# A change to a kernel

A Trainium2 kernel in raw Bass. Each change is traced through the code before it is run; then its result is given, and at the end why.

## The kernel

This version passes the check below. Parts that the changes do not touch are left out, as marked.

~~~python
from collections import namedtuple
from contextlib import ExitStack
import numpy as np
import concourse.bass as bass
from concourse import mybir
F32 = mybir.dt.float32
F32R = mybir.dt.float32r
U32 = mybir.dt.uint32
ALU = mybir.AluOpType
ACT = mybir.ActivationFunctionType
AX = mybir.AxisListType
P = 128
B, S, D = 8, 512, 128
H, HD = 16, 8
QT = S // P
NT = B * QT
G, J = 4, 4
NG = B * G
KV = 4
E, HID = 8, 512
HT = HID // P
V1 = HD + 1
NBLK = NT + E
EPS = 1e-5
SCALE = float(1.0 / np.sqrt(HD))
MROW = 32
PAIRS = J // 2
KSLOT = PAIRS * S
TILE = 64
ROWS = 4 * HD
IMAGE = ROWS + 2
VCOLS = G * QT * J * V1
VSLOTS = 3
RING = 4
EXPS = 3
HALF = S // 2
AHEAD = 2
def wait(eng, sem, value):
    if isinstance(value, int) and value <= 0:
        return
    eng.wait_ge(sem, value)
def batches(eng, body):
    for b in range(B):
        body(b)
def cols(tile, start, n):
    return tile[:, bass.ds(start, n)]
class Core:
    pass
def sems(ctx, nc, tag, names):
    handles, fields, values = [], [], []
    for entry in names.split():
        name, _, n = entry.partition(":")
        new = [nc.alloc_semaphore(name=f"{tag}_{name}{i}") for i in range(int(n or 1))]
        handles += new
        fields.append(name)
        values.append(new if n else new[0])
    def clear():
        nc.clear_and_free_semaphores(handles)
        nc.all_engine_barrier()
    ctx.callback(clear)
    return namedtuple("Sems", fields)(*values)
def inverse_root(eng, link, c, value, out):
    half, odd = c.root[:, 0:QT], c.root[:, QT:2 * QT]
    link(eng.tensor_scalar(half, value, EPS, None, ALU.add))
    link(eng.tensor_tensor(out, half, c.minus_half[:, :], ALU.pow))
    link(eng.tensor_tensor(odd, out, out, ALU.mult))
    link(eng.tensor_tensor(odd, odd, half, ALU.mult))
    link(eng.tensor_scalar(odd, odd, -0.5, 1.5, ALU.mult, ALU.add))
    link(eng.tensor_tensor(out, out, odd, ALU.mult))
def chain(eng, sem):
    count = [0]
    def link(ins):
        count[0] += 1
        ins.then_inc(sem, 1)
        eng.wait_ge(sem, count[0])
    return link
def by_token(x):
    return x.rearrange("p (t d) -> p t d", t=QT)
def each(x):
    return x.rearrange("p (t o) -> p t o", o=1).broadcast_to((P, QT, D))
def setup(nc, c, a):
    with ExitStack() as ctx:
        s = sems(ctx, nc, "set", "swapped spread zero")
        block = ctx.enter_context(nc.Block())
        @block.sync
        def _(sp):
            def load_x(b):
                sp.dma_start(cols(c.X, b * S, S).rearrange("p (t d) -> p t d", t=QT),
                             a["x"][b].rearrange("(t p) d -> p t d", p=P)).then_inc(c.x_loaded[b], 16)
            loads = [
                (c.ln[:, 0:1], a["ln1_w"].rearrange("(p o) -> p o", o=1)),
                (c.ln[:, 1:2], a["ln1_b"].rearrange("(p o) -> p o", o=1)),
                (c.ln[:, 2:3], a["ln2_w"].rearrange("(p o) -> p o", o=1)),
                (c.ln[:, 3:4], a["ln2_b"].rearrange("(p o) -> p o", o=1)),
                (c.wqk[:, :], a["w_qk"]), (c.wv_ffn[:, :], a["w_v_ffn"]),
            ]
            c.first_loads = len(loads)
            load_x(0)
            for dst, src in loads:
                sp.dma_start(dst, src).then_inc(c.weights, 16)
            for b in range(1, B):
                load_x(b)
        @block.gpsimd
        def _(pool):
            nc.gpsimd.memset(c.ident[:, :], 0.0)
            nc.gpsimd.memset(c.upper[:, :], 1.0)
            nc.gpsimd.memset(c.minus_half[:, :], -0.5)
            nc.gpsimd.memset(c.ones[:, :], 1.0).then_inc(s.spread, 1)
            pool.wait_ge(s.spread, 1)
            nc.gpsimd.affine_select(out=c.ident[:, :], in_=c.ident[:, :], compare_op=ALU.not_equal, fill=1.0,
                                    base=0, pattern=[[-1, P]], channel_multiplier=1)
            nc.gpsimd.affine_select(out=c.upper[:, :], in_=c.upper[:, :], compare_op=ALU.is_gt, fill=0.0,
                                    base=0, pattern=[[1, P]], channel_multiplier=-1)
            nc.gpsimd.iota(c.blocks_i[:, :], pattern=[[1, NBLK]], base=0, channel_multiplier=0)
            nc.gpsimd.iota(c.thresh_i[:, :], pattern=[[P, NT]], base=0, channel_multiplier=0)
            nc.gpsimd.iota(c.down_i[:, :], pattern=[[-1, E]], base=E, channel_multiplier=0).then_inc(s.spread, 1)
            nc.gpsimd.memset(c.K[:, :].bitcast(F32), -1.0)
            nc.gpsimd.memset(c.V[:, :], 1.0)
        @block.scalar
        def _(act):
            act.wait_ge(s.zero, 1)
            act.dma_start(c.q_scratch[:, :, ROWS:IMAGE, :].rearrange("g t r n -> (g t) (r n)"),
                          c.zero[:, :].rearrange("p (o d) -> p o d", o=1).broadcast_to((P, 2 * NG * 2 * KSLOT // P // D, D)))\
                .then_inc(c.zeroed, 16)
            nc.scalar.activation(c.warm[:, :], c.zero[:, 0:1], ACT.Sqrt)
        @block.vector
        def _(dve):
            nc.vector.memset(c.zero[:, :], 0.0).then_inc(s.zero, 1)
            nc.vector.memset(c.reset[:, :], 1.0).then_inc(s.swapped, 1)
            nc.vector.memset(c.Q[:, :].bitcast(F32), 0.0)
            nc.vector.memset(c.bank[7], 0.0)
            dve.wait_ge(s.swapped, 1)
            nc.vector.memset(c.reset[:, :].rearrange("p (e t) -> p e t", e=E)[:, :, 0:1], 0.0)
            dve.wait_ge(s.spread, 2)
            nc.vector.tensor_copy(c.blocks[:, :], c.blocks_i[:, :])
            nc.vector.tensor_copy(c.thresh[:, :], c.thresh_i[:, :])
            nc.vector.tensor_copy(c.down[:, :], c.down_i[:, :])
def late_loads(sp, c, a):
    loads = [
        (c.wproj[:, :], a["w_proj"]), (c.gate_w[:, :], a["gate_w"]),
        (c.gate_b[:, :], a["gate_b"].rearrange("(o e) -> o e", o=1).broadcast_to((P, E))),
    ]
    assert len(loads) == c.late_loads
    for dst, src in loads:
        sp.dma_start(dst, src).then_inc(c.late, 16)
def later_loads(c, a):
    def rows(i):
        return c.sorted_x.rearrange("(p r) d -> p r d", p=P)[:, E * i:E * (i + 1), :]
    zeros = c.zero[:, :].rearrange("p (o d) -> p o d", o=1).broadcast_to((P, E, D))
    loads = [(c.w1[:, e * HID:(e + 1) * HID], a["w1"][e]) for e in range(E)]
    loads += [(cols(c.w2, e * HID, HID).rearrange("p (k n) -> p k n", k=HT), a["w2"][e].rearrange("(k p) n -> p k n", p=P))
# ... lines 152 to 159 left out
def gather_outputs(pool, c, b, gathered):
    for t in range(QT * b, QT * (b + 1)):
        pool.indirect_dma_start(
            c.N[:, t * D:(t + 1) * D], None,
            c.sorted_y[:, :], bass.IndirectOffsetOnAxis(ap=c.pos[:, t:t + 1], axis=0)).then_inc(gathered, 16)
def combine(dve, c, s, b, gathered, count):
    dve.wait_ge(gathered, count)
    n, y, x = (cols(v, b * S, S) for v in (c.N, c.Y, c.X))
    c.nc.vector.tensor_tensor(n, n, y, ALU.add).then_inc(s.summed, 1)
    dve.wait_ge(s.summed, b + 1)
    c.nc.vector.scalar_tensor_tensor(out=x, in0=n, scalar=0.5, in1=x, op0=ALU.mult, op1=ALU.add)\
        .then_inc(s.combined, 1)
Turn = namedtuple("Turn", "first end engine done")
CONSUMER = {"max": "dve", "rows": "dve", "out": "dve", "gate": "dve", "z": "act", "q": "act", "qs": "act", "k": "act",
            "ks": "act", "v": "act", "a": "act", "proj": "act", "n": "act"}
class Plan:
    def __init__(self, kinds):
        self.kinds = kinds
        self.last = G * len(kinds)
        self.turns, self.release = {}, []
        self.done = {"dve": 0, "act": 0}
# ... lines 181 to 185 left out
        for n in range(-4, 0):
            self.both(n)
        for n in range(self.last):
            for kt in range(QT):
                if n + AHEAD < self.last:
                    self.put([("max", n + AHEAD, kt, j) for j in range(J)])
                self.group(n, kt)
        for n in range(self.last, self.last + 6):
            self.both(n)
    def ffn(self, b):
        return self.kinds[b]
    def has(self, b):
        return 0 <= b < len(self.kinds)
    def put(self, names):
        for i, name in enumerate(names):
            width = 1 + (i == len(names) - 1 and len(names) % 2)
            engine = CONSUMER[name[0]]
            first = len(self.release)
            self.done[engine] += width
            self.turns[name] = Turn(first, first + width, engine, self.done[engine])
            self.release += [(engine, self.done[engine])] * width
    def maxima(self, n):
        for qt in range(QT):
            self.put([("max", n, qt, j) for j in range(J)])
    def slot(self, n, kt):
        names = []
        r = n % G
        if r == 3 and self.has((n - 7) // G):
            names += [("a" if kt == 0 else "proj", (n - 7) // G)]
        if r == 1 and self.has((n - 9) // G) and self.ffn((n - 9) // G):
            names += [("n" if kt == 0 else "gate", (n - 9) // G)]
        if r == 0 and self.has((n + 8) // G):
            names += [("z" if kt == 0 else "q", (n + 8) // G)]
        if r == 1 and self.has((n + 7) // G) and not self.ffn((n + 7) // G):
            names += [("qs" if kt == 0 else "k", (n + 7) // G)]
        if r == 2 and self.has((n + 6) // G):
            b = (n + 6) // G
            names += [("v" if kt else "k" if self.ffn(b) else "ks", b)]
        return names
    def group(self, n, kt):
        names = []
        if kt == 0 and 1 <= n + 1 < self.last:
            names += [("rows", n + 1)]
        if kt == 2 and 1 <= n <= self.last:
            names += [("out", n - 1)]
        if kt in (0, 2):
            names += self.slot(n, kt)
        self.groups[n, kt] = names
        self.put(names)
    def both(self, n):
        self.group(n, 0)
        self.group(n, 2)
def stream(nc, c, a, label, kinds):
    plan = Plan(kinds)
    turns, last = plan.turns, plan.last
    nb = len(kinds)
    first_ffn = kinds.index(True)
    gathers = label > 0
    with ExitStack() as ctx:
        s = sems(ctx, nc, f"s{label}", "filled freed evacuated first max_hi split recip max_rows:4 q_loaded:4 k_loaded:4 "
                 "scores probs pv out_copied links dve_links first_stored:2 var_ready std_ready normed renormed stats:2 moments:2 added combined roped hi lo:2 "
                 "stored:2 gathered:8")
        block = ctx.enter_context(nc.Block())
        ring, scp = c.bank[0:RING], c.bank[RING:RING + EXPS]
# ... lines 250 to 253 left out
        full, hi, lo = ([v[:, i * S:(i + 1) * S] for i in range(2)] for v in (c.full, c.hi, c.lo))
        def tokens(tile, b):
            return cols(tile, b % B * S, S)
        def parts(j):
            r = TILE * (j % 2)
            return slice(r, r + TILE)
        def mcol(n, j, qt):
            return 16 * (n % 2) + 8 * (j % 2) + 4 * (j // 2) + qt
        def filled(eng, *name):
            eng.wait_ge(s.filled, turns[name].end)
        def released(eng, *name):
            t = turns[name]
            eng.wait_ge(s.freed if t.engine == "dve" else s.evacuated, t.done)
        def stored(eng, i, b):
            size = (64, 32)[i]
            if b == 1:
                eng.wait_ge(s.first_stored[i], size)
            wait(eng, s.stored[i], size * (b - 1))
        def store(eng, i, b, done):
            at = b % B * G
            for part, src in enumerate((hi[i], lo[i])):
                for copy in range(2 - i):
                    r = HD * ((2 - i) * part + copy)
                    eng.dma_start((c.q_scratch, c.k_scratch)[i][at:at + G, :, r:r + HD, :].rearrange("g t d n -> (g t) (d n)"),
                                  src).then_inc(done, 16)
        def combine_batch(eng, link, done, b):
            n, y, x = tokens(c.N, b), tokens(c.Y, b), tokens(c.X, b)
            link(eng.tensor_tensor(n, n, y, ALU.add))
            link(eng.tensor_scalar(n, n, 0.5, None, ALU.mult))
            done(eng.tensor_tensor(x, x, n, ALU.add))
        def norm_batch(eng, link, b, root):
            r, both = c.rstd[:, 0:QT], c.rstd[:, QT:2 * QT]
            mean, var = c.moments[:, 0, :, 0], c.moments[:, 0, :, 1]
            x, y, n = by_token(tokens(c.X, b)), by_token(tokens(c.Y, b)), by_token(c.normed[:, :])
            root(var, r)
            link(eng.tensor_tensor(n, x, each(mean), ALU.subtract))
            if plan.ffn(b):
                link(eng.tensor_tensor(y, n, each(r), ALU.mult))
                link(eng.tensor_tensor(both, r, r, ALU.mult))
                link(eng.tensor_tensor(both, both, var, ALU.mult))
                root(both, r)
                eng.tensor_tensor(n, y, each(r), ALU.mult).then_inc(s.normed, 1)
            else:
                eng.tensor_tensor(n, n, each(r), ALU.mult).then_inc(s.normed, 1)
        def rotate_batch(eng, link, i):
            link(eng.tensor_tensor(full[i], full[i], c.cos[:, :], ALU.mult))
            link(eng.tensor_tensor(c.swap[:, :], c.swap[:, :], c.sin[:, :], ALU.mult))
            eng.tensor_tensor(full[i], full[i], c.swap[:, :], ALU.add).then_inc(s.roped, 1)
        def whole_ready(eng, i, b):
            if plan.ffn(b):
                released(eng, "k" if i else "q", b)
            else:
                eng.wait_ge(s.hi, 2 * b + i + 1)
        @block.sync
        def _(sp):
            def load_q(n):
                if n >= 4:
                    sp.wait_ge(s.scores, QT * J * (n - 3))
                if n % G == 0:
                    stored(sp, 0, n // G + 1)
                g = n % G
                for tile in range(2):
                    sp.dma_start(c.Q[TILE * tile:TILE * tile + IMAGE, g * KSLOT:(g + 1) * KSLOT].bitcast(F32),
                                 c.q_scratch[n % NG, tile, :, :]).then_inc(s.q_loaded[g], 16)
            def load_k(n):
                if n % G == 0:
                    stored(sp, 1, n // G + 1)
                g = n % G
                for tile in range(2):
                    src = c.k_scratch[n % NG, tile, :, :].rearrange("(o r) n -> o r n", o=1).broadcast_to((2, 2 * HD, KSLOT))
                    sp.dma_start(c.K[TILE * tile:TILE * tile + ROWS, g * KSLOT:(g + 1) * KSLOT].bitcast(F32), src)\
                        .then_inc(s.k_loaded[g], 16)
            def rows_of_max(n):
                g = n % G
                if n:
                    released(sp, "rows", n)
                else:
                    sp.wait_ge(s.first, 2)
                for tile in range(2):
                    r = TILE * tile + ROWS
                    sp.dma_start(c.Q[r:r + 2, g * KSLOT:(g + 1) * KSLOT].bitcast(F32).rearrange("i (a n) -> i a n", n=P),
                                 c.maxT[16 * tile:16 * tile + 16, n % 2 * P:(n % 2 + 1) * P].bitcast(F32))\
                        .then_inc(s.max_rows[g], 16)
            later = later_loads(c, a) if label == 0 else []
            if label == 0:
                sp.wait_ge(c.zeroed, 16)
            for i in range(2):
                whole_ready(sp, i, 0)
                sp.wait_ge(s.lo[i], 1)
                store(sp, i, 0, s.first_stored[i])
            for n in range(-3, last):
                if n + 3 < last:
                    load_q(n + 3)
                    load_k(n + 3)
                if n >= -1 and n + 1 < last:
                    rows_of_max(n + 1)
                if n == 0 and label == 0:
                    late_loads(sp, c, a)
                if n >= 1 and later:
                    dst, src = later.pop(0)
                    sp.dma_start(dst, src).then_inc(c.rest, 16)
            for g in range(G):
                sp.wait_ge(s.max_rows[g], 32 * nb)
            if label == 0:
                sp.wait_ge(c.rest, 16 * len(later_loads(c, a)))
        @block.gpsimd
        def _(pool):
            link = chain(pool, s.links)
            r = c.rstd[:, 0:QT]
            def combine_outputs(b):
                pool.wait_ge(s.gathered[b], 16 * QT)
                combine_batch(nc.gpsimd, link, lambda ins: ins.then_inc(s.combined, 1), b)
            def norm(b):
                pool.wait_ge(s.moments[0], b + 1)
                pool.wait_ge(s.normed, b)
                filled(pool, "z", b - 1)
                norm_batch(nc.gpsimd, link, b, lambda value, out: inverse_root(nc.gpsimd, link, c, value, out))
                pool.wait_ge(s.normed, b + 1)
            def norm_again(f):
                i = f - first_ffn
                pool.wait_ge(s.moments[1], i + 1)
                mean, var = c.moments[:, 1, :, 0], c.moments[:, 1, :, 1]
                y, n = by_token(tokens(c.Y, f)), by_token(tokens(c.N, f))
                inverse_root(pool, link, c, var, r)
                link(nc.gpsimd.tensor_tensor(n, y, each(mean), ALU.subtract))
                nc.gpsimd.tensor_tensor(n, n, each(r), ALU.mult).then_inc(s.renormed, 1)
                pool.wait_ge(s.renormed, i + 1)
            def rotate(i, b):
                released(pool, "ks" if i else "qs", b)
                rotate_batch(nc.gpsimd, link, i)
            def low_part(i, b):
                whole_ready(pool, i, b)
                stored(pool, i, b)
                nc.gpsimd.tensor_tensor(lo[i].bitcast(F32R), full[i], hi[i], ALU.subtract).then_inc(s.lo[i], 1)
                pool.wait_ge(s.lo[i], b + 1)
                store(pool, i, b, s.stored[i])
            def add(f):
                released(pool, "proj", f)
                res = tokens(c.Y if plan.ffn(f) else c.X, f)
                nc.gpsimd.tensor_tensor(res, res, c.added[:, :], ALU.add).then_inc(s.added, 1)
                pool.wait_ge(s.added, f + 1)
            for n in range(-11, last + 6):
                k = n % G
                if k == 0 and plan.has((n - 8) // G) and plan.ffn((n - 8) // G):
                    norm_again((n - 8) // G)
                if k == 1:
                    b = (n + 7) // G
                    if b and plan.has(b) and plan.ffn(b):
                        low_part(0, b)
                    elif b and plan.has(b):
                        rotate(0, b)
                    if gathers and 0 <= (n + 11) // G < B:
                        gather_outputs(pool, c, (n + 11) // G, s.gathered[(n + 11) // G])
                if k == 2:
                    b = (n + 6) // G
                    if b and plan.has(b) and plan.ffn(b):
                        low_part(1, b)
                    elif b and plan.has(b):
                        low_part(0, b)
                        rotate(1, b)
                    if gathers and 0 < (n + 10) // G < B:
                        combine_outputs((n + 10) // G)
                if k == 3:
                    b = (n + 5) // G
                    if b and plan.has(b) and not plan.ffn(b):
                        low_part(1, b)
                    if (n + 9) // G and plan.has((n + 9) // G):
                        norm((n + 9) // G)
                    if plan.has((n - 7) // G):
                        add((n - 7) // G)
        @block.tensor
        def _(pe):
            def bank_for(*name):
                t = turns[name]
                for u in range(t.first, t.end):
                    if u >= RING:
                        engine, done = plan.release[u - RING]
                        pe.wait_ge(s.freed if engine == "dve" else s.evacuated, done)
                return ring[t.first % RING]
            def fill(ins, *name):
                t = turns[name]
                ins.then_inc(s.filled, t.end - t.first)
            def max_score(n, qt, j):
                bank = bank_for("max", n, qt, j)
                fill(nc.tensor.matmul(bank, q4[parts(j), n % G, j // 2, qt * P:(qt + 1) * P],
                                      k4[parts(j), n % G, j // 2, :], start=True, stop=True), "max", n, qt, j)
            def turn_max(n):
                pe.wait_ge(s.split, n + 1)
                bank = bank_for("rows", n) if n else outp
                ins = nc.tensor.transpose(bank[0:32, 0:P], c.split[:, 32 * (n % 2):32 * (n % 2) + 32].bitcast(F32), c.ident[:, :])
                if n:
                    fill(ins, "rows", n)
                else:
                    ins.then_inc(s.first, 1)
            def score(n, kt, j):
                x = (n * QT + kt) * J + (j ^ 1)
                wait(pe, s.probs, x - EXPS + 1)
                nc.tensor.matmul(scp[x % EXPS][:, :], k4[parts(j), n % G, j // 2, kt * P:(kt + 1) * P],
                                 q4[parts(j), n % G, j // 2, :], start=True, stop=True).then_inc(s.scores, 1)
            def weigh(n, kt, half):
                if half == 0:
# ... lines 455 to 465 left out
            def turn_out(n):
                bank = bank_for("out", n)
                pe.wait_ge(s.out_copied, n + 1)
                for t in range(QT):
                    ins = nc.tensor.transpose(bank[:, t * P:(t + 1) * P], c.outT[:, t * P:(t + 1) * P], c.ident[:, :])
                fill(ins, "out", n)
            def turn_normed(b):
                bank = bank_for("z", b)
                pe.wait_ge(s.normed, b + 1)
                for t in range(QT):
                    ins = nc.tensor.transpose(bank[:, t * P:(t + 1) * P], c.normed[:, t * P:(t + 1) * P], c.ident[:, :])
                fill(ins, "z", b)
            def project(kind, b):
                if kind in ("q", "k"):
                    w = c.wqk if plan.ffn(b) else c.wqk_mid
                else:
                    w = c.wqk_rot
                i = kind[0] == "k"
                bank = bank_for(kind, b)
                released(pe, "z", b)
                fill(nc.tensor.matmul(bank, w[:, i * D:(i + 1) * D], c.zT[:, :], start=True, stop=True), kind, b)
            def project_v(b):
                wv, nv = (c.wv_ffn, D) if plan.ffn(b) else (c.wv, KV * HD)
                bank = bank_for("v", b)
                released(pe, "z", b)
                for t in range(QT):
                    ins = nc.tensor.matmul(bank[:, t * nv:(t + 1) * nv], c.zT[:, t * P:(t + 1) * P], wv[:, :],
                                           start=True, stop=True)
                fill(ins, "v", b)
            def turn_attended(f):
                bank = bank_for("a", f)
                released(pe, "out", G * f + G - 1)
                n = tokens(c.N, f)
                for t in range(QT):
                    ins = nc.tensor.transpose(bank[:, t * P:(t + 1) * P], n[:, t * P:(t + 1) * P], c.ident[:, :])
                fill(ins, "a", f)
            def project_out(f):
                bank = bank_for("proj", f)
                released(pe, "a", f)
                if label == 0 and f == 0:
                    pe.wait_ge(c.late, 16 * c.late_loads)
                weight = c.wproj if plan.ffn(f) else c.wo
                for t in range(QT):
                    ins = nc.tensor.matmul(bank[:, t * P:(t + 1) * P], c.turned[:, t * P:(t + 1) * P], weight[:, :],
                                           start=True, stop=True)
                fill(ins, "proj", f)
            def turn_renormed(f):
                bank = bank_for("n", f)
                pe.wait_ge(s.renormed, f - first_ffn + 1)
                n = tokens(c.N, f)
                for t in range(QT):
                    ins = nc.tensor.transpose(bank[:, t * P:(t + 1) * P], n[:, t * P:(t + 1) * P], c.ident[:, :])
                fill(ins, "n", f)
            def gate(f):
                bank = bank_for("gate", f)
                released(pe, "n", f)
                for t in range(QT):
                    ins = nc.tensor.matmul(bank[:, t * E:(t + 1) * E], c.turned[:, t * P:(t + 1) * P], c.gate_w[:, :],
                                           start=True, stop=True)
                fill(ins, "gate", f)
            def group(n, kt):
                for kind, i in plan.groups.get((n, kt), ()):
# ... lines 528 to 541 left out
                    elif kind == "gate":
                        gate(i)
                    else:
                        project(kind, i)
            def all_maxima(n):
                pe.wait_ge(s.q_loaded[n], 32)
                pe.wait_ge(s.k_loaded[n], 32)
                for qt in range(QT):
                    for j in range(J):
                        max_score(n, qt, j)
            def step(n, kt):
                m = n + AHEAD
                if kt == 0:
                    pe.wait_ge(s.max_rows[n % G], 32 * (n // G + 1))
                    if m < last:
                        pe.wait_ge(s.q_loaded[m % G], 32 * (m // G + 1))
                        pe.wait_ge(s.k_loaded[m % G], 32 * (m // G + 1))
                for half in range(2):
                    for i, j in enumerate((2 * half + 1, 2 * half)):
                        if half == 1:
                            score(n, kt, j)
                        if m < last:
                            max_score(m, kt, 2 * half + i)
                        if half == 0:
# ... lines 566 to 579 left out
            for n in range(-4, 0):
                group(n, 0)
                group(n, 2)
            for n in range(last):
                for kt in range(QT):
                    step(n, kt)
            for half in range(2):
                weigh(last - 1, QT - 1, half)
            for n in range(last, last + 6):
                group(n, 0)
                group(n, 2)
        @block.scalar
        def _(act):
            def evacuated(ins, *name):
                t = turns[name]
                ins.then_inc(s.evacuated, t.end - t.first)
            def copy_out(n):
                act.wait_ge(s.pv, 4 * n + 4)
                if n:
                    filled(act, "out", n - 1)
                nc.scalar.activation(c.outT[:, :], outp[:, :], ACT.Copy).then_inc(s.out_copied, 1)
            def copy_z(b, bank):
                if b:
                    filled(act, "v", b - 1)
                if plan.ffn(b):
                    ins = nc.scalar.activation(c.zT[:, :], bank, ACT.Identity, bias=c.ln[:, 1:2], scale=c.ln[:, 0:1])
                else:
                    ins = nc.scalar.activation(c.zT[:, :], bank, ACT.Copy)
                evacuated(ins, "z", b)
            def copy_qk(kind, b, bank):
                i = int(kind[0] == "k")
                if len(kind) > 1:
                    wait(act, s.roped, 2 * b + i)
                    evacuated(nc.scalar.activation(c.swap[:, :], bank, ACT.Copy), kind, b)
                    return
                stored(act, i, b)
                ins = nc.scalar.activation(full[i], bank, ACT.Copy)
                if plan.ffn(b):
                    ins = nc.scalar.activation(hi[i].bitcast(F32R), bank, ACT.Copy)
                evacuated(ins, kind, b)
            def high_part(i, b):
                act.wait_ge(s.roped, 2 * b + i + 1)
                nc.scalar.activation(hi[i].bitcast(F32R), full[i], ACT.Copy).then_inc(s.hi, 1)
            def copy_v(b, bank):
                v = cols(c.V, b % VSLOTS * VCOLS, VCOLS)
                if plan.ffn(b):
                    ins = nc.scalar.activation(v.rearrange("p (h e) -> p h e", e=V1)[:, :, 0:HD],
                                               bank.rearrange("p (h d) -> p h d", d=HD), ACT.Copy)
                else:
                    h = QT * G
                    ins = nc.scalar.activation(v.rearrange("p (h j e) -> p h j e", h=h, j=J)[:, :, :, 0:HD],
                                               bank[:, 0:h * HD].rearrange("p (h j d) -> p h j d", h=h, j=1)
                                               .broadcast_to((P, h, J, HD)), ACT.Copy)
                evacuated(ins, "v", b)
            def copy_attended(f, bank):
                if f:
                    filled(act, "gate" if plan.ffn(f - 1) else "proj", f - 1)
                evacuated(nc.scalar.activation(c.turned[:, :], bank, ACT.Copy), "a", f)
            def copy_added(f, bank):
                wait(act, s.added, f)
                evacuated(nc.scalar.activation(c.added[:, :], bank, ACT.Copy), "proj", f)
            def copy_renormed(f, bank):
                evacuated(nc.scalar.activation(c.turned[:, :], bank, ACT.Identity, bias=c.ln[:, 3:4],
                                               scale=c.ln[:, 2:3]), "n", f)
            def group(n, kt):
# ... lines 645 to 648 left out
                for kind, i in plan.groups.get((n, kt), ()):
# ... lines 650 to 661 left out
                    elif kind == "n":
                        copy_renormed(i, bank)
                    else:
                        copy_qk(kind, i, bank)
            if label == 0:
# ... lines 667 to 676 left out
            for n in range(-4, 0):
                group(n, 0)
                group(n, 2)
            for n in range(last):
                for kt in range(QT):
                    wait(act, s.pv, QT * n + kt - 3)
                    for j in range(J):
                        x = (n * QT + kt) * J + j
                        act.wait_ge(s.scores, x + 1)
                        nc.scalar.activation(prob[:, kt, j ^ 1, :], scp[x % EXPS][:, :], ACT.Exp,
                                             scale=SCALE).then_inc(s.probs, 1)
                    if kt == 0 and n:
                        copy_out(n - 1)
                    group(n, kt)
            copy_out(last - 1)
            for n in range(last, last + 6):
                group(n, 0)
                group(n, 2)
        @block.vector
        def _(dve):
            def freed(ins, *name):
                t = turns[name]
                ins.then_inc(s.freed, t.end - t.first)
            def take_max(n, qt, half):
                j = 2 * half
                u = turns["max", n, qt, j].first
                filled(dve, "max", n, qt, j + 1)
                at = mcol(n, j, qt)
                k = u % RING
                nc.vector.tensor_reduce(c.maxima[:, at:at + 9:8],
                                        c.banks[:, k * S:(k + 2) * S].rearrange("p (m n) -> p m n", m=2),
                                        AX.X, ALU.max).then_inc(s.freed, 2)
            def split_max(n):
                released(dve, "max", n, QT - 1, J - 1)
                whole = cols(c.maxima, 16 * (n % 2), 16).rearrange("p (t m) -> p t m", t=2)
                parts = cols(c.split, 32 * (n % 2), 32).rearrange("p (t i m) -> p t i m", t=2, i=2)
                nc.vector.tensor_copy(parts[:, :, 0, :], whole).then_inc(s.max_hi, 1)
                dve.wait_ge(s.max_hi, n + 1)
                nc.vector.tensor_tensor(parts[:, :, 1, :], whole, parts[:, :, 0, :].bitcast(F32), ALU.subtract)\
                    .then_inc(s.split, 1)
            def copy_rows(n):
                if n >= 2:
                    dve.wait_ge(s.max_rows[(n - 2) % 4], 32 * ((n - 2) // 4 + 1))
                if n:
                    bank = ring[turns["rows", n].first % RING]
                    filled(dve, "rows", n)
                else:
                    bank = outp
                    dve.wait_ge(s.first, 1)
                ins = nc.vector.tensor_copy(cols(c.maxT, n % 2 * P, P), bank[0:32, 0:P])
                if n:
                    freed(ins, "rows", n)
                else:
                    ins.then_inc(s.first, 1)
            def normalise(n):
                filled(dve, "out", n)
                turned = ring[turns["out", n].first % RING].rearrange("p (t j r) -> p t j r", t=QT, j=J)
                rec = cols(c.recip, n % 2 * QT * J, QT * J).rearrange("p (t j) -> p t j", t=QT)
                nc.vector.reciprocal(rec, turned[:, :, :, HD]).then_inc(s.recip, 1)
                dve.wait_ge(s.recip, n + 1)
                dst = tokens(c.N, n // G).rearrange("p (t g j d) -> p t g j d", t=QT, g=G, j=J)[:, :, n % G, :, :]
                freed(nc.vector.tensor_tensor(dst, turned[:, :, :, 0:HD],
                                              rec.rearrange("p t (j o) -> p t j o", o=1).broadcast_to((P, QT, J, HD)),
                                              ALU.mult), "out", n)
            def add_gate_bias(f):
                if label == 0 and f == 0:
                    dve.wait_ge(c.late, 16 * c.late_loads)
                filled(dve, "gate", f)
                bank = ring[turns["gate", f].first % RING]
                freed(nc.vector.tensor_tensor(
                    cols(c.logits, f % B * QT * E, QT * E).rearrange("p (t e) -> p t e", t=QT),
                    bank[:, 0:QT * E].rearrange("p (t e) -> p t e", t=QT),
                    c.gate_b[:, :].rearrange("p (o e) -> p o e", o=1).broadcast_to((P, QT, E)),
                    ALU.add), "gate", f)
            def group(n, kt):
                for kind, i in plan.groups.get((n, kt), ()):
                    if kind == "rows":
                        copy_rows(i)
                    elif kind == "out":
                        normalise(i)
                    elif kind == "gate":
                        add_gate_bias(i)
            def statistics(which, src, tiles):
                for t in tiles:
                    ins = nc.vector.bn_stats(c.stats[:, which, t, :], src[:, t * D:(t + 1) * D])
                return ins
            def moments(which, i, ready):
                dve.wait_ge(s.stats[which], i + 1)
                wait(dve, ready, i)
                for t in range(QT):
                    ins = nc.vector.bn_aggr(c.moments[:, which, t, :], c.stats[:, which, t, :])
                ins.then_inc(s.moments[which], 1)
            def before_norm(b, kt):
                x = tokens(c.X, b)
                if kt == 2:
                    if gathers and b < B:
                        wait(dve, s.combined, b)
                    elif gathers:
                        dve.wait_ge(s.added, b - B + 1)
                    else:
                        dve.wait_ge(c.x_loaded[b], 16)
                    wait(dve, s.moments[0], b)
# ... lines 779 to 782 left out
            def before_norm_again(f, kt):
                y, i = tokens(c.Y, f), f - first_ffn
                if kt == 0:
                    dve.wait_ge(s.added, f + 1)
                    wait(dve, s.moments[1], i)
                    statistics(1, y, (0, 1))
                if kt == 1:
                    statistics(1, y, (2, 3)).then_inc(s.stats[1], 1)
                    moments(1, i, s.renormed)
            def norms(n, kt):
                if n % G == 2 and plan.has((n + 10) // G):
                    before_norm((n + 10) // G, kt)
                if n % G == 0 and plan.has((n - 8) // G) and plan.ffn((n - 8) // G):
                    before_norm_again((n - 8) // G, kt)
            def all_maxima(n):
                for qt in range(QT):
                    for half in range(2):
                        take_max(n, qt, half)
# ... lines 801 to 803 left out
            def rotate_first(i):
                released(dve, "ks" if i else "qs", 0)
                rotate_batch(nc.vector, link, i)
            def low_first(i):
                whole_ready(dve, i, 0)
                nc.vector.tensor_tensor(lo[i].bitcast(F32R), full[i], hi[i], ALU.subtract).then_inc(s.lo[i], 1)
# ... lines 810 to 816 left out
            def root_first(value, out):
                roots[0] += 1
                nc.vector.tensor_scalar(c.root[:, 0:QT], value, EPS, None, ALU.add).then_inc(s.var_ready, 1)
                dve.wait_ge(s.std_ready, roots[0])
                link(nc.vector.reciprocal(out, c.root[:, QT:2 * QT]))
# ... lines 822 to 833 left out
            for n in range(-4, 0):
                for kt in range(QT):
                    norms(n, kt)
            for n in range(last):
                for kt in range(QT):
                    if n + AHEAD < last:
                        take_max(n + AHEAD, kt, 0)
                        take_max(n + AHEAD, kt, 1)
# ... lines 842 to 844 left out
                    norms(n, kt)
            for n in range(last, last + 6):
                for kt in range(QT):
                    group(n, kt)
                    norms(n, kt)
def route(nc, c, stage):
    with ExitStack() as ctx:
        s = sems(ctx, nc, f"r{stage}", "chain onehot counted positions scattered")
        block = ctx.enter_context(nc.Block())
        TE = NT * E
# ... lines 855 to 863 left out
        def te(x):
            return x.rearrange("p (t e) -> p t e", e=E)
        def et(x):
            return x.rearrange("p (e t) -> p e t", e=E)
        def inner(x, n):
            return x.rearrange("p (a o) -> p a o", o=1).broadcast_to((P, x.shape[1], n))
        def outer(x, n):
            return x.rearrange("p (o a) -> p o a", o=1).broadcast_to((P, n, x.shape[1]))
        @block.vector
        def _(dve):
            links = [0]
            def link(ins):
                links[0] += 1
                ins.then_inc(s.chain, 1)
                dve.wait_ge(s.chain, links[0])
            lg = te(c.logits[:, :])
            link(nc.vector.tensor_reduce(top, lg, AX.X, ALU.max))
            link(nc.vector.tensor_tensor(te(mask), lg, inner(top, E), ALU.is_equal))
            link(nc.vector.tensor_tensor(te(val), te(mask), outer(c.down[:, :], NT), ALU.mult))
            link(nc.vector.tensor_reduce(best, te(val), AX.X, ALU.max))
            nc.vector.memset(ones8, 1.0)
            nc.vector.tensor_tensor(te(onehot), te(val), inner(best, E), ALU.is_equal).then_inc(s.onehot, 1)
            dve.wait_ge(s.counted, 2)
            link(nc.vector.tensor_copy(et(tot), te(tot_ps[:, 0:TE]).rearrange("p t e -> p e t")))
            link(nc.vector.tensor_tensor_scan(inc, c.reset[:, :], tot, 0.0, ALU.mult, ALU.add))
            link(nc.vector.tensor_tensor(off, inc, tot, ALU.subtract))
            cnt = et(inc)[:, :, NT - 1]
            link(nc.vector.tensor_tensor(et(mask), cnt.rearrange("p (e o) -> p e o", o=1).broadcast_to((P, E, NT)),
                                         outer(c.thresh[:, :], E), ALU.is_gt))
            link(nc.vector.tensor_reduce(nblk, et(mask), AX.X, ALU.add))
            link(nc.vector.tensor_tensor_scan(ends, ones8, nblk, 0.0, ALU.mult, ALU.add))
            link(nc.vector.tensor_tensor(base, ends, nblk, ALU.subtract))
            link(nc.vector.tensor_scalar(base, base, float(P), None, ALU.mult))
            link(nc.vector.tensor_tensor(et(off), et(off), inner(base, NT), ALU.add))
            link(nc.vector.tensor_tensor(te(val), te(rank_ps[:, 0:TE]), et(off).rearrange("p e t -> p t e"), ALU.add))
            link(nc.vector.tensor_tensor(te(val), te(val), te(onehot), ALU.mult))
            link(nc.vector.tensor_reduce(posf, te(val), AX.X, ALU.add))
            nc.vector.tensor_copy(c.pos[:, :], posf).then_inc(s.positions, 1)
            bg = big.rearrange("p (b e) -> p b e", e=E)
            link(nc.vector.tensor_tensor(bg, inner(c.blocks[:, :], E), outer(ends, NBLK), ALU.is_ge))
            link(nc.vector.tensor_reduce(blk, bg, AX.X, ALU.add))
            link(nc.vector.tensor_scalar(blk, blk, float(E - 1), float(HID), ALU.min, ALU.mult))
            link(nc.vector.tensor_copy(c.expert_at[:, :], blk[0:1, :]))
        @block.tensor
        def _(pe):
            pe.wait_ge(s.onehot, 1)
            nc.tensor.matmul(rank_ps[:, 0:TE], c.upper[:, :], onehot, start=True, stop=True).then_inc(s.counted, 1)
            nc.tensor.matmul(tot_ps[:, 0:TE], c.ones[:, :], onehot, start=True, stop=True).then_inc(s.counted, 1)
        @block.gpsimd
        def _(pool):
            pool.wait_ge(s.positions, 1)
            for t in range(NT):
                nc.gpsimd.indirect_dma_start(
                    c.sorted_x[:, :], bass.IndirectOffsetOnAxis(ap=c.pos[:, t:t + 1], axis=0),
                    c.N[:, t * D:(t + 1) * D], None).then_inc(s.scattered, 16)
            pool.wait_ge(s.scattered, 16 * NT)
def experts(nc, c, stage):
    with ExitStack() as ctx:
        s = sems(ctx, nc, f"e{stage}", "loaded:4 turned uT hidden gelu hidden_turned hT out out_copied stored:4")
        block = ctx.enter_context(nc.Block())
        w = c.work
# ... lines 925 to 932 left out
        def blocks(eng, step):
            for r in range(ring):
                step(r, r, 0)
            with eng.Fori(0, (turns - 2) // 2) as pair:
                for turn in range(2):
                    for r in range(ring):
                        step(ring * 2 * pair + ring * (turn + 1) + r, r, 2 * pair + (turn + 1))
            for r in range(ring):
                step(NBLK - ring + r, r, turns - 1)
        def exists(i):
            return not isinstance(i, int) or i < NBLK
        @block.sync
        def _(sp):
            def load(i, r, k):
                wait(sp, s.turned, i - ring + 1)
                sp.dma_start(x_sb[r], c.sorted_x[bass.ds(i * P, P), :]).then_inc(s.loaded[r], 16)
            def step(i, r, k):
                if exists(i + 3):
                    load(i + 3, (r + 3) % ring, k)
            for i in range(3):
                load(i, i, 0)
            blocks(sp, step)
        @block.gpsimd
        def _(pool):
            def step(i, r, k):
                pool.wait_ge(s.out_copied, i + 1)
                pool.dma_start(c.sorted_y[bass.ds(i * P, P), :], y_sb[r]).then_inc(s.stored[r], 16)
            blocks(pool, step)
            for r in range(ring):
                pool.wait_ge(s.stored[r], 16 * NBLK // ring)
        @block.tensor
        def _(pe):
            def turn(i, r, k):
                pe.wait_ge(s.loaded[r], 16 * (k + 1))
                wait(pe, s.uT, i - 1)
                nc.tensor.transpose(Tp[r % 2][:, 0:P], x_sb[r], c.ident[:, :]).then_inc(s.turned, 1)
            def hidden(i, par, at):
                pe.wait_ge(s.uT, i + 1)
                wait(pe, s.gelu, i - 1)
                nc.tensor.matmul(hp[par][:, :], uT[par], cols(c.w1, at, HID), start=True, stop=True).then_inc(s.hidden, 1)
            def turn_hidden(i, par):
                pe.wait_ge(s.gelu, i + 1)
                wait(pe, s.hT, i - 1)
                for t in range(HT):
                    ins = nc.tensor.transpose(hTp[par][:, t * P:(t + 1) * P], h_sb[par][:, t * P:(t + 1) * P], c.ident[:, :])
                ins.then_inc(s.hidden_turned, 1)
            def output(i, par, at):
                pe.wait_ge(s.hT, i + 1)
                wait(pe, s.out_copied, i - 1)
                for t in range(HT):
                    ins = nc.tensor.matmul(yp[par][:, 0:D], hT[par][:, t * P:(t + 1) * P], cols(c.w2, at + t * D, D),
                                           start=(t == 0), stop=(t == HT - 1))
                ins.then_inc(s.out, 1)
            def expert(i):
                return pe.value_load(c.expert_at[0:1, bass.ds(i, 1)], min_val=0, max_val=(E - 1) * HID)
            following = [None]
            def step(i, r, k):
                if exists(i + 2):
                    turn(i + 2, (r + 2) % ring, k + (r + 2) // ring)
                turn_hidden(i, r % 2)
                if exists(i + 1):
                    if r == 0:
                        following[0] = expert(i + 1)
                    hidden(i + 1, (r + 1) % 2, following[0])
                own = expert(i)
                if r < ring - 1 and exists(i + 2):
                    following[0] = expert(i + 2)
                output(i, r % 2, own)
            turn(0, 0, 0)
            turn(1, 1, 0)
            hidden(0, 0, expert(0))
            blocks(pe, step)
        @block.scalar
        def _(act):
            def affine(i, par):
                act.wait_ge(s.turned, i + 1)
                wait(act, s.hidden, i - 1)
                nc.scalar.activation(uT[par], Tp[par][:, 0:P], ACT.Identity, bias=c.ln[:, 3:4],
                                     scale=c.ln[:, 2:3]).then_inc(s.uT, 1)
            def gelu(i, par):
                act.wait_ge(s.hidden, i + 1)
                wait(act, s.hidden_turned, i - 1)
                nc.scalar.activation(h_sb[par], hp[par][:, :], ACT.Gelu_apprx_tanh).then_inc(s.gelu, 1)
            def step(i, r, k):
                if exists(i + 2):
                    affine(i + 2, r % 2)
                if exists(i + 1):
                    gelu(i + 1, (r + 1) % 2)
            affine(0, 0)
            affine(1, 1)
            gelu(0, 0)
            blocks(act, step)
        @block.vector
        def _(dve):
            def step(i, r, k):
                dve.wait_ge(s.hidden_turned, i + 1)
                wait(dve, s.out, i - 1)
                nc.vector.tensor_copy(hT[r % 2], hTp[r % 2][:, :]).then_inc(s.hT, 1)
                dve.wait_ge(s.out, i + 1)
                wait(dve, s.stored[r], 16 * k)
                nc.vector.tensor_copy(y_sb[r], yp[r % 2][:, 0:D]).then_inc(s.out_copied, 1)
            blocks(dve, step)
def finish(nc, c, out):
    with ExitStack() as ctx:
        s = sems(ctx, nc, "fin", "gathered:8 summed combined stored")
        block = ctx.enter_context(nc.Block())
        @block.gpsimd
        def _(pool):
            for b in range(B):
                gather_outputs(pool, c, b, s.gathered[b])
        @block.vector
        def _(dve):
            for b in range(B):
                combine(dve, c, s, b, s.gathered[b], 16 * QT)
        @block.sync
        def _(sp):
            for b in range(B):
                sp.wait_ge(s.combined, b + 1)
                sp.dma_start(out[b].rearrange("(t p) d -> p t d", p=P),
                             cols(c.X, b * S, S).rearrange("p (t d) -> p t d", t=QT)).then_inc(s.stored, 16)
            sp.wait_ge(s.stored, 16 * B)
def build(nc, a, out):
    with ExitStack() as ctx:
        def sb(name, shape, dt=F32):
            return ctx.enter_context(nc.sbuf_tensor(name, shape, dt))
        c = Core()
        c.nc = nc
        c.late, c.weights = ctx.enter_context(nc.semaphore("late")), ctx.enter_context(nc.semaphore("weights"))
        c.x_loaded = [ctx.enter_context(nc.semaphore(f"x_loaded{b}")) for b in range(B)]
        c.late_loads = 3
        c.rest, c.zeroed = ctx.enter_context(nc.semaphore("rest")), ctx.enter_context(nc.semaphore("zeroed"))
        c.X, c.Y, c.N = (sb(n, [P, B * S]) for n in ("X", "Y", "N"))
        c.Q, c.K = (sb(n, [P, 4 * KSLOT], F32R) for n in ("Q", "K"))
        c.V = sb("V", [P, VSLOTS * VCOLS])
        c.work = sb("work", [P, QT * J * S])
        c.outT = sb("outT", [P, S])
        c.w1, c.w2 = sb("w1", [P, E * HID]), sb("w2", [P, E * HID])
        c.wqk, c.wv_ffn, c.wproj, c.wo = sb("wqk", [P, 2 * D]), sb("wv_ffn", [P, D]), sb("wproj", [P, D]), sb("wo", [P, D])
        c.wqk_mid, c.wqk_rot, c.wv = sb("wqk_mid", [P, 2 * D]), sb("wqk_rot", [P, 2 * D]), sb("wv", [P, KV * HD])
        c.gate_w, c.gate_b, c.ln = sb("gate_w_sb", [P, E]), sb("gate_b_sb", [P, E]), sb("ln", [P, 4])
        c.cos, c.sin = sb("cos_sb", [P, S]), sb("sin_sb", [P, S])
# ... lines 1074 to 1088 left out
        c.banks = banks = ctx.enter_context(nc.psum_tensor("banks", [P, 8 * 512], F32))
        c.bank = [banks[:, i * 512:(i + 1) * 512] for i in range(8)]
        c.q_scratch = nc.dram_tensor("q_scratch", [NG, 2, IMAGE, KSLOT], F32).ap()
        c.k_scratch = nc.dram_tensor("k_scratch", [NG, 2, 2 * HD, KSLOT], F32).ap()
        c.sorted_x = nc.dram_tensor("sorted_x", [NBLK * P, D], F32).ap()
        c.sorted_y = nc.dram_tensor("sorted_y", [NBLK * P, D], F32).ap()
# ... lines 1095 to 1102 left out
def rope_tables():
    half = HD // 2
    inv = (np.float32(1.0) / np.float32(10000.0) ** (np.arange(half, dtype=np.float32) * np.float32(2.0) / np.float32(HD)))
    freq = np.arange(S, dtype=np.float32)[None, :] * inv.astype(np.float32)[:, None]
    cos, sin = np.cos(freq).astype(np.float32), np.sin(freq).astype(np.float32)
    return (np.tile(np.concatenate([cos, cos]), (H, 1)), np.tile(np.concatenate([-sin, sin]), (H, 1)))
def by_tile(heads):
    return np.asarray(heads).reshape(G, PAIRS, 2, HD, -1).transpose(0, 2, 3, 1, 4).reshape(P, -1)
def kernel(**inputs):
    import concourse.bacc as bacc
# ... lines 1113 to 1121 left out
    q_mid = np.asarray(inputs["L0_attn_w_q"])
    k_mid = np.repeat(np.asarray(inputs["L0_attn_w_k"]).reshape(D, KV, 1, HD), J, axis=2).reshape(D, D)
    def swapped(w):
        return w.reshape(D, H, 2, HD // 2)[:, :, ::-1, :].reshape(D, D)
    def columns(q, k):
        return np.ascontiguousarray(np.concatenate([by_tile(q.T).T, by_tile(k.T).T], axis=1))
# ... lines 1128 to 1135 left out
    for k, v in data.items():
        arrays[f"in_{k}"] = v
        args[k] = nc.dram_tensor(f"in_{k}", v.shape, mybir.dt.from_np(v.dtype), kind="ExternalInput").ap()
    out = nc.dram_tensor("out_x", (B, S, D), F32, kind="ExternalOutput").ap()
# ... lines 1140 to 1143 left out
~~~

## The check

Each version is built for the chip and then run in the instruction-level simulator with its race detector on. The run must end, and the outputs must be finite and agree with the reference within bounds. A version can fail by a data race, a semaphore race, a deadlock, NaN or inf, wrong values, a read of memory that it has not written, or a refusal by the build. The simulator fills memory that was never written with NaN and refuses most reads of bytes that still belong to an earlier tile. The race detector takes semaphore waits and drains, with what follows from them, as order. Queue order serves between TensorE's matmuls and transposes, except in the row-tile case below; on another engine it does not order a compute instruction's write after an earlier compute instruction's read, whatever the distance. It also counts as data races, when nothing orders them, two engines on one PSUM bank and 32-partition quadrant, reads included; two matmuls from different row tiles of one tiling mode into one bank and quadrant; and two Pool instructions in which different Q7 cores both read or both write the same 16 partitions, the cores being counted from each operand's start partition. A wait on an engine's compute instruction covers its earlier compute instructions. Most reads of SBUF or PSUM bytes last written under another tensor's name are refused, padding included.

## Change 1, to the kernel above

~~~diff
--- before.py
+++ after.py
@@ -315,14 +315,6 @@
                 for tile in range(2):
                     sp.dma_start(c.Q[TILE * tile:TILE * tile + IMAGE, g * KSLOT:(g + 1) * KSLOT].bitcast(F32),
                                  c.q_scratch[n % NG, tile, :, :]).then_inc(s.q_loaded[g], 16)
-            def load_k(n):
-                if n % G == 0:
-                    stored(sp, 1, n // G + 1)
-                g = n % G
-                for tile in range(2):
-                    src = c.k_scratch[n % NG, tile, :, :].rearrange("(o r) n -> o r n", o=1).broadcast_to((2, 2 * HD, KSLOT))
-                    sp.dma_start(c.K[TILE * tile:TILE * tile + ROWS, g * KSLOT:(g + 1) * KSLOT].bitcast(F32), src)\
-                        .then_inc(s.k_loaded[g], 16)
             def rows_of_max(n):
                 g = n % G
                 if n:
@@ -344,7 +336,6 @@
             for n in range(-3, last):
                 if n + 3 < last:
                     load_q(n + 3)
-                    load_k(n + 3)
                 if n >= -1 and n + 1 < last:
                     rows_of_max(n + 1)
                 if n == 0 and label == 0:
@@ -360,6 +351,16 @@
         def _(pool):
             link = chain(pool, s.links)
             r = c.rstd[:, 0:QT]
+            def load_k(n):
+                if n >= 4:
+                    pool.wait_ge(s.scores, QT * J * (n - 3))
+                if n % G == 0:
+                    stored(pool, 1, n // G + 1)
+                g = n % G
+                for tile in range(2):
+                    src = c.k_scratch[n % NG, tile, :, :].rearrange("(o r) n -> o r n", o=1).broadcast_to((2, 2 * HD, KSLOT))
+                    pool.dma_start(c.K[TILE * tile:TILE * tile + ROWS, g * KSLOT:(g + 1) * KSLOT].bitcast(F32), src)\
+                        .then_inc(s.k_loaded[g], 16)
             def combine_outputs(b):
                 pool.wait_ge(s.gathered[b], 16 * QT)
                 combine_batch(nc.gpsimd, link, lambda ins: ins.then_inc(s.combined, 1), b)
@@ -394,6 +395,8 @@
                 pool.wait_ge(s.added, f + 1)
             for n in range(-11, last + 6):
                 k = n % G
+                if 0 <= n + 3 < last:
+                    load_k(n + 3)
                 if k == 0 and plan.has((n - 8) // G) and plan.ffn((n - 8) // G):
                     norm_again((n - 8) // G)
                 if k == 1:
~~~

### Trace

1. The diff, hunk by hunk.
- Hunk 1 deletes `load_k` from the SP block. It wrote `c.K` rows `TILE*tile : +ROWS`, read `c.k_scratch`, and incremented `s.k_loaded[g]` by 16 twice.
- Hunk 2 deletes its call in SP's `for n in range(-3, last)`.
- Hunk 3 adds `load_k` to the Pool block, with a new `s.scores >= QT*J*(n-3)` wait for n >= 4.
- Hunk 4 calls `load_k(n + 3)` at the top of Pool's loop, for Pool n = -3 to last-4.

2. Waits that went with the removed block. On SP, `load_k(n)` followed `load_q(n)`, whose `sp.wait_ge(s.scores, QT * J * (n - 3))` protected the K slot as well. The Pool copy carries that wait: m=4 waits for 16, m=5 for 32, m=15 for 192. The max scores of group m-4 are issued two groups ahead of its scores on the same PE queue, and the Trainium skill states that matmuls complete in program order. Slot reuse is therefore covered. SP keeps its own scores and `stored(sp, 0, ...)` waits for Q.

3. Operand legality. The transfer is F32 DRAM to a bitcast F32 view of SBUF, with no cast or transpose, and leading partition runs of 64 rows. Issuing it from GpSimd is allowed. `-1.0` in K is memset by Pool in `setup`, before this stream. Each `k_loaded[g]` still receives 32 per group from one issuer, so its thresholds `32 * (m // G + 1)` still match.

4. Is the scratch data present for later batches? m=4 is loaded at Pool n=1 and calls `stored(pool, 1, 2)`, which is `s.stored[1] >= 32`. Batch 1's K store comes from `low_part(1, 1)`, at Pool n=-2 (ffn) or n=-1 (not ffn), both earlier on Pool. That wait is satisfiable if Pool gets there.

5. First trips on Pool.
- n=-5: `norm(1)`, waiting on `s.moments[0] >= 2` and `filled(pool, "z", 0)`.
- n=-3: `load_k(0)` waits `s.first_stored[1] >= 32`, which SP's prologue store supplies after `low_first(1)` on DVE. Both K[0] DMAs are then issued. Next, k = -3 % 4 = 1 and b = (−3+7)//4 = 1, so Pool runs `low_part(0, 1)` or `rotate(0, 1)`.
- n=-2: only here is `load_k(1)` issued.

6. What does Pool wait for at n=-3, between `load_k(0)` and `load_k(1)`? If batch 1 is ffn, `whole_ready(pool, 0, 1)` is `released(eng, "k" if i else "q", b)`, that is ("q", 1). `slot` places q with `(n + 8) // G` = 1 at n=-4, kt=2. If it is not ffn, `released(pool, "qs", 1)` is required, and `(n + 7) // G` = 1 with r == 1 puts it at n=-3, kt=0. In both cases the PE must run `group(-4, ...)` or `group(-3, ...)`, and ACT must evacuate the result.

7. When does the PE run those groups? The printed tail of the PE block is `for n in range(-4, 0): group(n, 0); group(n, 2)`, then `step`, then the last `weigh` and trailing groups. `all_maxima` appears nowhere in that tail, and `plan.groups` never receives a "max" name. `step(n, kt)` computes maxima only for m = n+AHEAD, starting at 2. Maxima 0 and 1 must therefore come from `all_maxima(0)` and `all_maxima(1)` in the prologue ahead of the -4 loop (its lines are partly left out, in `step` and after). DVE's printed tail has the same form.

8. `all_maxima(1)` begins with `pe.wait_ge(s.q_loaded[n], 32)` and `pe.wait_ge(s.k_loaded[n], 32)` with n=1. Formerly SP issued K[1] at its own n=-2, needing only batch 0 to be stored. Now the chain is:
- PE at `all_maxima(1)` needs `k_loaded[1] >= 32`.
- `k_loaded[1]` needs Pool n=-2.
- Pool n=-2 needs Pool n=-3 finished, hence "q" 1 or "qs" 1 released.
- That needs PE `group(-4, 2)` or `group(-3, 0)`, queued behind `all_maxima(1)`.
This is a closed cycle. Could batch 1 be absent? `kinds` spans at least the B=8 batches combined through `tokens`, and `plan.has(1)` guards work that the passing stream needs. `label` does not alter the cycle.

9. Could another engine break it? ACT evacuates "q" 1 only after the matmul fills the ring. SP issues no K load any more. DVE cannot increment `k_loaded`. No other printed line increments `s.k_loaded`.

10. Steady state, for completeness: Pool n=1 waits for scores 16, before `low_part(0, 2)` or `rotate(0, 2)`. K[4] is needed at PE step 2, after 32 scores are issued. That part could progress; the start cannot.

11. Weighing. Slot protection, counts and operands hold. The cycle of step 8 depends on no timing and precedes any output. The forecast is a hang in the prologue of the first stream: PE stuck on `k_loaded[1]`, Pool stuck on batch 1's q evacuation.

Verdict before the run: it deadlocks (chance of passing: 4 in 100).

### Result

The version deadlocked.

~~~text
DeadlockException: Deadlock detected!
simulate(): machine quiescent with 5 timeline(s) still parked — deadlock:
  Core 0: PL waits for ACT, ACT waits for PE, PE waits for PL.
  The program has branches, so an instruction said to be still to come may never run.
  Core 0: PL is stuck at I-415 (EventSemaphore, just before kernel.py:388): s0_evacuated0 (Sem114) is 8 and must be >= 12. ACT I-4997 (Activation, kernel.py:608) would add 2, but comes 1 instruction after I-4996, where ACT is stuck; 51 more instructions would add to it.
  Core 0: ACT is stuck at I-4996 (EventSemaphore, just before kernel.py:608): s0_filled0 (Sem112) is 24 and must be >= 42. PE I-1051 (Matmult, kernel.py:441) would add 1, but comes 1 instruction after I-1050, where PE is stuck; 618 more instructions would add to it.
  Core 0: PE is stuck at I-1050 (EventSemaphore, just before kernel.py:441): s0_k_loaded1 (Sem128) is 0 and must be >= 32. PL I-422 (DMACopy, kernel.py:362) would add 16, but comes 6 instructions after I-415, where PL is stuck; 15 more instructions would add to it.
  Core 0: DVE is stuck at I-6460 (EventSemaphore, just before kernel.py:709): s0_filled0 (Sem112) is 24 and must be >= 26. PE I-1051 (Matmult, kernel.py:441) would add 1, but comes 1 instruction after I-1050, where PE is stuck; 618 more instructions would add to it.
  Core 0: SP is stuck at I-154 (DMACopy, kernel.py:326): s0_freed0 (Sem113) is 16 and must be >= 37. DVE I-6461 (TensorReduce, kernel.py:709) would add 2, but comes 1 instruction after I-6460, where DVE is stuck; 318 more instructions would add to it.
~~~

## Trying a fix

Step 8 found this cycle: PL at I-415 has `s0_evacuated0` 8 of 12, ACT `s0_filled0` 24 of 42, PE `s0_k_loaded1` 0 of 32. A repair can issue `load_k(1)` before `low_part(0, 1)`; slots 0 to 3 need only batch 0's store.

~~~diff
--- before.py
+++ after.py
@@ -396,5 +396,8 @@
             for n in range(-11, last + 6):
                 k = n % G
-                if 0 <= n + 3 < last:
+                if n == -3:
+                    for m in range(4):
+                        load_k(m)
+                if 4 <= n + 3 < last:
                     load_k(n + 3)
                 if k == 0 and plan.has((n - 8) // G) and plan.ffn((n - 8) // G):
~~~

Pool at n=-3 already passed `load_k(0)`, and loads 1 to 3 fill other slots without a further wait, so `all_maxima(1)` can proceed. From Pool n=1 the scores wait asks only for PE steps before n, while step n needs K[n+2], issued one Pool iteration earlier. Counts stay at 32 per group. The remaining risk is a left-out prologue line of a later stream that orders its work differently. Chance of passing: 87 in 100.

The patched version passed the check.

The run confirms that issuing groups 0 to 3 in Pool's n=-3 pass, ahead of `low_part(0, 1)`, opens the start and that the later streams also end; it was not run on a chip. The patch cures the fault: one edge of the cycle is gone. Every K load stays on Pool, so the change gives nothing up, and no other printed place needs mending.

## Why change 1 failed

The rule, from the code and the message, is that an in-order instruction stream cannot issue a load placed behind a wait that needs that load. In the passing kernel SP issued `load_k` beside `load_q`, with groups 0 to 3 behind no batch-1 evacuation. The Trainium skill names an unsatisfiable set of waits as a cause of hangs, so a chip would hang too (not run).

The trace in hindsight. Step 8 decided it, and its cycle holds. Step 3 has a false detail that does not touch the verdict: each K transfer writes `ROWS` = 4 * 8 = 32 partitions, not 64 (`TILE` = 64 is only the spacing of the two starts). The message settles step 6's open branch: 12 is the four batch-0 evacuations plus z 1 and q 1, two each, so batch 1 takes the `released` path for "q". Step 7 rested on left-out lines when it placed `all_maxima(0)` and `all_maxima(1)` before the -4 loop. Filled 24, with PE on `k_loaded1`, is batch 0's 8 plus group 0's 16 maxima; ACT's target of 42 adds group 1's 16 and z 1's 2, which confirms that order. Step 8's batch count was inferred from unprinted `kinds`, and Pool's stuck wait shows that batch 1 exists. ACT stops one turn before q 1, at z 1, in the same cycle. The patched version passed, which bears out step 10's view that the steady state could progress.

To carry over. When DMA issues move to another engine's queue, list every wait that now precedes each load there, and follow each back through the other engines to see whether it needs that same load.
